# A change to a kernel

A Trainium2 kernel in raw Bass. Each change is traced through the code before it is run; then its result is given, and at the end why.

## The inputs

From the reference program:

~~~python
kernel_name = 'mk_adaln_attn_ffn_d1_seqx_r8_4520e3'
~~~

The reference program's inputs, by name, type and shape:

~~~text
x: float32 [16, 128, 128]
cond_1024: float32 [16, 128]
L0_cond_weight: float32 [128, 128]
L0_attn_w_qkv: float32 [192, 128]
L0_attn_w_proj: float32 [128, 128]
L0_attn_q_gain: float32 [16]
L0_cond2_Wx: float32 [128, 512]
L0_cond2_Wh: float32 [128, 512]
L0_cond2_b: float32 [512]
L0_ffn_clip_x: float32 [1]
L0_ffn_clip_down: float32 [1]
L0_ffn_w_gate: float32 [352, 128]
L0_ffn_w_up: float32 [352, 128]
L0_ffn_w_down: float32 [128, 352]
~~~

## The kernel

This version passes the check below. Parts that the changes do not touch are left out, as marked.

~~~python
from contextlib import ExitStack
import numpy as np
import concourse.bass as bass
from concourse import mybir
ALU = mybir.AluOpType
ACT = mybir.ActivationFunctionType
AX = mybir.AxisListType
F32 = mybir.dt.float32
F16 = mybir.dt.float16
BF16 = mybir.dt.bfloat16
I32 = mybir.dt.int32
P = 128
ROPE_BASE = 10000.0
QMAX = 127.0
MAGIC = 1.5 * 2.0 ** 23
# ... lines 16 to 19 left out
def adaln_attention_lstm_ffn(nc, xT, condT, cond_w, w_qkv, w_proj, q_gain, Wx, Wh, b, clip_x,
                             clip_down, w_gate, w_up, w_down, rope, outT):
    D, B, S = xT.shape
    HEADS = q_gain.shape[0]
    HD = D // HEADS
    KV = (w_qkv.shape[0] - D) // (2 * HD)
    REP = HEADS // KV
    NQKV = w_qkv.shape[0]
    NQK = (HEADS + KV) * HD
    GROUP = 64
    GATES = Wx.shape[1] // P
    I = w_gate.shape[0]
    IC = -(-I // P)
    I_LAST = I - (IC - 1) * P
    STACK = 32
    assert D == P and S == P and HD == 8 and REP == 4 and KV == 4
    TOK = B * S
    QUAD = 4 * S
    NQUAD = TOK // QUAD
    BANK_STEPS = 512 // (GATES * B)
    ROWS = STACK
    BLOCKS = S // ROWS
    BODY = ROWS
    with ExitStack() as ctx:
        def sb(name, shape, dt):
            return ctx.enter_context(nc.sbuf_tensor(name, shape, dt))
        def sem(name):
            return ctx.enter_context(nc.semaphore(name))
        bank = [ctx.enter_context(nc.psum_tensor(f"bank{i}", [P, 512], F32)) for i in range(8)]
        xT_sb = sb("xT_sb", [P, B, S], F32)
        cond_sb = sb("cond_sb", [P, B], F32)
        condw_sb = sb("condw_sb", [P, D], F32)
        w_nat = sb("w_nat", [P, 3, D], F32)
        gain_sb = sb("gain_sb", [P, HEADS], F32)
        wx_sb = sb("wx_sb", [P, GATES * P], F32)
        wh_sb = sb("wh_sb", [P, GATES * P], F32)
        bias_sb = sb("bias_sb", [1, GATES * P], F32)
        clip_sb = sb("clip_sb", [P, 2], F32)
        ffn_nat = sb("ffn_nat", [P, 3, 3 * P], F32)
        rope_sb = sb("rope_sb", [P, 2, HD], F32)
        ident_f = sb("ident_f", [P, P], F32)
# ... lines 61 to 64 left out
        row_sel = sb("row_sel", [P, REP, ROWS], F32)
        row_one = sb("row_one", [P, ROWS], F32)
# ... lines 67 to 71 left out
        demod = sb("demod", [P, B], F32)
        rs_tmp = sb("rs_tmp", [P, B * (HEADS + KV)], F32)
        rs_x = sb("rs_x", [P, B * (HEADS + KV)], F32)
        rms = sb("rms", [P, B * (HEADS + KV)], F32)
        mod_x = sb("mod_x", [P, B, S], F32)
        modT = sb("modT", [P, B, S], F32)
        qkv = sb("qkv", [P, B, NQKV], F32)
        sq_rot = sb("sq_rot", [P, 2 * B * NQK], F32)
        sq, rot = sq_rot[:, 0:B * NQK], sq_rot[:, B * NQK:2 * B * NQK]
# ... lines 81 to 87 left out
        v_all = mod_x[:, :, :].rearrange("p b (g e) -> p b g e", g=KV)
        yT_sb = sb("yT_sb", [P, 2, P], F32)
        recip = sb("recip", [P, 2, KV], F32)
        y_tok = sb("y_tok", [P, B, KV * HD], F32)
        y_sq = sb("y_sq", [P, B, KV * HD], F32)
        y_sum = sb("y_sum", [P, B], F32)
        rms_y = sb("rms_y", [P, 3, B], F32)
# ... lines 95 to 101 stand in the diff
        tw_b = sb("tw_b", [P, 3, D], BF16)
        tw_q = sb("tw_q", [P, 3, D], F32)
        tw_r = sb("tw_r", [P, 3, D], BF16)
        tw_s = sb("tw_s", [P, 6], BF16)
        tw_i = sb("tw_i", [P, 6], F32)
        gain_n = sb("gain_n", [P, HEADS], F32)
# ... lines 108 to 118 left out
        wmax = sb("wmax", [P, 4], F32)
        wexp = sb("wexp", [P, 4], I32)
        fmax = sb("fmax", [P, 3, 3], F32)
        fscale = sb("fscale", [P, 3, 3], F32)
        finv = sb("finv", [P, 3, 3], F32)
        fq_f = sb("fq_f", [P, 3, 3 * P], F32)
        fq = sb("fq", [P, 3, 3 * P], BF16)
# ... lines 126 to 132 left out
        h_ffn = sb("h_ffn", [P, IC, TOK], F32)
        h_max = sb("h_max", [P, NQUAD * IC], F32)
        hid_max = sb("hid_max", [P, S // BANK_STEPS], F32)
        kT_rows = h_ffn[:, 0:2, :].rearrange("p k t -> p (k t)").bitcast(F16).rearrange("p (b g k) -> p b g k", b=B, g=KV)
# ... lines 137 to 145 left out
        ld_x = [sem(f"ld_x{i}") for i in range(NQUAD)]
        ld_cond = sem("ld_cond")
        ld_tern = sem("ld_tern")
        ld_small = sem("ld_small")
        ld_lstm = sem("ld_lstm")
        ld_ffn = sem("ld_ffn")
        consts = sem("consts")
        pads = sem("pads")
# ... lines 154 to 159 left out
        lin_ready = sem("lin_ready")
        modT_ready = sem("modT_ready")
        tern_ready = sem("tern_ready")
# ... lines 163 to 168 left out
        rotated = sem("rotated")
        hi_ready = sem("hi_ready")
        factor_ready = sem("factor_ready")
        scaled = sem("scaled")
        finv_ready = sem("finv_ready")
# ... lines 174 to 183 left out
        twp_ready = sem("twp_ready")
        demod_read = sem("demod_read")
        wpT_psum = sem("wpT_psum")
        wpT_ready = sem("wpT_ready")
        v_pads = sem("v_pads")
# ... lines 189 to 195 stand in the diff
        inverted = sem("inverted")
        y_ready = sem("y_ready")
# ... lines 198 to 204 left out
        ynT_ready = sem("ynT_ready")
# ... lines 206 to 208 left out
        wmax_ready = sem("wmax_ready")
        wmax_all = sem("wmax_all")
# ... lines 211 to 220 left out
        ffn_q = sem("ffn_q")
# ... lines 222 to 236 left out
        h_done = sem("h_done")
        hmaxed = sem("hmaxed")
        hclip = sem("hclip")
        hq_ready = sem("hq_ready")
# ... lines 241 to 246 stand in the diff
        SUM_AT = Y_AT + 4
        HEADS_AT = SUM_AT + B - 4
        RMS_AT = HEADS_AT + 1
        TURN_AT = RMS_AT + 2
        YNT_AT, PROJ_AT = TURN_AT + 1, TURN_AT + 1
        RESIDUAL_AT = PROJ_AT + REP
        SLOTS = RESIDUAL_AT + 1
        RSQ = 11
        def head_rows(g):
# ... lines 256 to 269 stand in the diff
            sp.dma_start(clip_sb[:, 1:2], clip_down.partition_broadcast(P)).then_inc(ld_small, 16)
# ... lines 271 to 277 stand in the diff
                sp.dma_start(ffn_nat[0:I_LAST, m, (IC - 1) * P:IC * P], w[(IC - 1) * P:I, :]).then_inc(ld_ffn, 16)
            sp.dma_start(ffn_nat[:, 2, 0:I], w_down).then_inc(ld_ffn, 16)
            for c in range(NQUAD):
                sp.wait_ge(out_ready, c + 1)
                sp.dma_start(outT[:, c * QUAD:(c + 1) * QUAD], out_sb[:, c % 2, :]).then_inc(stored[c], 16)
            for c in range(NQUAD):
                sp.wait_ge(stored[c], 16)
        @block.gpsimd
        def _(gp):
# ... lines 287 to 296 left out
            for j in range(REP):
                rows = slice(ROWS * j, ROWS * (j + 1))
                nc.gpsimd.affine_select(out=mask_rows[rows, :, :], in_=mask_rows[rows, :, :], compare_op=ALU.is_ge,
                                        fill=MASKED, base=0, pattern=[[0, KV], [-1, ROWS]],
                                        channel_multiplier=1).then_inc(consts, 1)
                gp.wait_ge(consts, 5 + j)
            nc.gpsimd.affine_select(out=mask_cols[:, :, :, :], in_=mask_cols[:, :, :, :], compare_op=ALU.is_ge, fill=MASKED,
                                    base=0, pattern=[[ROWS, BLOCKS], [0, HEADS], [1, ROWS]],
# ... lines 305 to 324 stand in the diff
                for bt in range(half * B // 2, (half + 1) * B // 2, 2):
                    ins = nc.gpsimd.tensor_tensor(rot4[:, bt:bt + 2, :, :], qk[:, bt:bt + 2, :, :],
# ... lines 327 to 332 stand in the diff
            for t, k in ((wh_sb, 1.0), (wx_sb, H_SCALE)):
                for part, f in ((slice(0, GATE_ORDER_IFO * P), 0.5), (slice(GATE_ORDER_IFO * P, GATES * P), 1.0)):
                    nc.gpsimd.tensor_scalar(t[:, part], t[:, part], factor, k * f, ALU.mult, ALU.mult).then_inc(scaled, 1)
            gp.wait_ge(scaled, 4)
            nc.gpsimd.tensor_scalar(wh_hi[:, :], wh_sb[:, :], 1.0, 1.0, ALU.mult, ALU.mult).then_inc(scaled, 1)
            gp.wait_ge(scaled, 5)
            nc.gpsimd.tensor_tensor(wh_lo[:, :], wh_sb[:, :], wh_hi[:, :], ALU.subtract).then_inc(scaled, 1)
            gp.wait_ge(scaled, 6)
            for part, f in ((slice(0, GATE_ORDER_IFO * P), 0.5), (slice(GATE_ORDER_IFO * P, GATES * P), 1.0)):
                nc.gpsimd.tensor_scalar(bias_sb[:, part], bias_sb[:, part], factor[0:1], H_SCALE * f, ALU.mult,
# ... lines 343 to 361 stand in the diff
                nc.gpsimd.tensor_tensor(y_sq[:, bs, :], y_tok[:, bs, :], y_tok[:, bs, :], ALU.mult).then_inc(y_sq_ready, 1)
            def scale_block(k, first):
                gp.wait_ge(rms_ready, k + 1)
                if not first:
                    gp.wait_ge(ynT_psum, k)
                nc.gpsimd.tensor_tensor(yn_tok[:, :, :], y_tok[:, :, :],
                                        rms_y[:, 2, :].unsqueeze(2).broadcast_to([P, B, KV * HD]), ALU.mult).then_inc(yn_ready, 1)
            def attend_block(k, first):
                for bt in range(B):
                    if bt % 4 == 2 and bt > 4:
                        square_quad(k, bt // 4 - 1)
# ... lines 373 to 378 stand in the diff
                gp.wait_ge(hclip, c + 1)
                tok = slice(c * QUAD, (c + 1) * QUAD)
                nc.gpsimd.tensor_scalar(hq[:, :, tok], h_ffn[:, :, tok], 1.0, -MAGIC, ALU.mult, ALU.add).then_inc(hq_ready, 1)
        @block.scalar
        def _(ac):
            def transposed_weights():
                ac.wait_ge(ternT_psum, 1)
# ... lines 386 to 391 stand in the diff
                                     bank[4 + n % 4][:, 0:2 * NQKV].rearrange("p (b c) -> p b c", b=2),
                                     ACT.Copy).then_inc(qkv_ready, 1)
                if n % 4 == 3:
                    half = slice((n // 4) * B // 2, (n // 4 + 1) * B // 2)
# ... lines 396 to 402 stand in the diff
                nc.scalar.activation(k_stack[:, bs, :, 0:HD], rot4[:, bs, HEADS:, :], ACT.Copy)
# ... lines 404 to 415 stand in the diff
                    ac.wait_ge(scores, BLOCKS * bt - BLOCKS)
                src = bank[c][:, 0:5 * P // 2].bitcast(F16).rearrange("p (j q) -> p j q", j=5)
                for g in range(KV):
                    nc.scalar.activation(kT_rows[head_rows(g), bt, g, :], src[head_rows(g), REP, :], ACT.Copy)
                nc.scalar.activation(qT[:, c, :, :, :], src[:, 0:REP, :].rearrange("p j (k q) -> p k j q", k=BLOCKS),
                                     ACT.Copy).then_inc(qkT_ready, 1)
# ... lines 422 to 488 left out
            for c in range(NQUAD):
                for k in range(IC):
                    n, rows = c * IC + k, (P if k < IC - 1 else I_LAST)
# ... lines 492 to 497 left out
            for c in range(NQUAD):
                tok = slice(c * QUAD, (c + 1) * QUAD)
                nc.scalar.activation(h_ffn[:, :, tok], h_ffn[:, :, tok], ACT.Copy, scale=xscale[:, 5:6],
                                     bias=MAGIC).then_inc(hrounded, 1)
        @block.tensor
        def _(pe):
            pe.wait_ge(consts, CONSTS)
            pe.wait_ge(sq_ready, 1)
# ... lines 506 to 514 stand in the diff
                ins = nc.tensor.transpose(bank[2][:, c * D:(c + 1) * D], tw[:, c, :], ident_f[:, :])
            ins.then_inc(ternT_psum, 1)
            pe.wait_ge(twp_ready, 4)
            pe.wait_ge(demod_read, 1)
            for j in range(REP):
                ins = nc.tensor.transpose(bank[3][:, j * D:(j + 1) * D], twp[:, j, :, :, :].rearrange("p r g e -> p (r g e)"), ident_f[:, :])
            ins.then_inc(wpT_psum, 1)
            pe.wait_ge(ternT_ready, 1)
            for n in range(B // 2):
# ... lines 524 to 529 stand in the diff
                                           start=True, stop=True)
                ins.then_inc(qkv_psum, 1)
            def transpose_stacks(bt, c, first):
# ... lines 533 to 536 left out
                for j in range(REP):
                    ins = nc.tensor.transpose(out[:, j, :], q_stack[:, bt, j, :, :], ident_h[:, :])
                ins.then_inc(qkT_psum, 1)
            def score_rows(bt, c, first):
                pe.wait_ge(qkT_ready, bt + 1)
                for k in range(BLOCKS):
# ... lines 543 to 548 left out
                    ins = nc.tensor.matmul(out[:, :, ROWS * k:keys], ident_b[:, :], mask_rows[:, :, :], start=False,
                                           stop=True, skip_group_check=True)
                    ins.then_inc(scores, 1)
            def query_stacks(bt, c, first):
# ... lines 553 to 556 left out
                for j in range(REP):
                    nc.tensor.matmul(out[:, :, j, :], q_stack[:, bt, j, :, :].rearrange("p g e -> p (g e)"), ident_h[:, :],
                                     start=(j == 0), stop=True, skip_group_check=True)
                for k in range(BLOCKS):
                    ins = nc.tensor.matmul(out[:, k, :, :], m_stack[:, c, k, :, :].rearrange("p g e -> p (g e)"),
# ... lines 562 to 568 stand in the diff
                    bt = 2 * i + c
                    if halves == 2 and c == 1:
# ... lines 571 to 598 left out
            def weigh_values(k, bt, c, first):
# ... lines 600 to 605 left out
                for g in range(KV):
                    ins = nc.tensor.matmul(bank[5 + 2 * c][head_rows(g), 0:P], v_all[:, bt, g, :],
                                           probs[:, c, g * P:(g + 1) * P], start=True, stop=True,
                                           tile_position=(0, STACK * g))
                ins.then_inc(pv_done, 1)
            def turn_batch(k, bt, c, first):
# ... lines 612 to 616 left out
                    pe.wait_ge(rsq, RSQ * k)
                nc.tensor.transpose(bank[6][:, 0:P], yT_sb[:, c, :], ident_f[:, :]).then_inc(turned, 1)
# ... lines 619 to 624 stand in the diff
                pe.wait_ge(yn_ready, k + 1)
                for quad in range(NQUAD):
                    ins = nc.tensor.transpose(bank[7][:, quad * P:(quad + 1) * P],
                                              yn_tok[:, 4 * quad:4 * quad + 4, :].rearrange("p b e -> p (b e)"), ident_f[:, :])
                ins.then_inc(ynT_psum, 1)
            def project(k, j, first):
                if j == 0:
                    pe.wait_ge(ynT_ready, k + 1)
                    if not first:
# ... lines 634 to 641 stand in the diff
                if s < B:
                    score_cols(k, s, s % 2, first and s < 2)
# ... lines 644 to 650 left out
                if s == TURN_AT:
                    turn_block(k)
                if PROJ_AT <= s < PROJ_AT + REP:
                    project(k, s - PROJ_AT, first)
# ... lines 655 to 661 stand in the diff
                if piece < GATES:
                    nc.tensor.matmul(out, bias_sb[:, g * P:(g + 1) * P], ones_row[:, 0:BANK_STEPS * B],
                                     start=(piece == 0), stop=False, skip_group_check=True)
                else:
                    ins = nc.tensor.matmul(out, wx_sb[:, g * P:(g + 1) * P],
# ... lines 667 to 747 left out
            for c in range(NQUAD):
# ... lines 749 to 753 left out
                for k in range(IC):
                    rows = P if k < IC - 1 else I_LAST
                    ins = nc.tensor.matmul(bank[2 + c % 2][:, :], fqT[0:rows, 2, k, :],
                                           hq[0:rows, k, c * QUAD:(c + 1) * QUAD], start=(k == 0),
                                           stop=(k == IC - 1))
                ins.then_inc(down_psum, 1)
        @block.vector
        def _(v):
            V = nc.vector
            done = [0]
            def then(ins):
# ... lines 765 to 798 stand in the diff
            V.tensor_tensor(condw_sq[:, :], condw_sb[:, :], condw_sb[:, :], ALU.mult).then_inc(sq_ready, 1)
            for r in range(NQUAD):
                v.wait_ge(ld_x[r], 16)
                V.tensor_tensor(mod_x[:, 4 * r:4 * r + 4, :], xT_sb[:, 4 * r:4 * r + 4, :],
                                ysT[:, 4 * r:4 * r + 4].unsqueeze(2).broadcast_to([P, 4, S]),
                                ALU.mult).then_inc(modx_ready, 1)
# ... lines 805 to 817 stand in the diff
            then(V.reciprocal(gain_max[:, 1:2], gain_max[:, 0:1]))
            then(V.tensor_scalar(gain_max[:, 2:3], gain_max[:, 0:1], float(np.float32(HD) ** np.float32(-0.5)), None, ALU.mult))
# ... lines 820 to 831 stand in the diff
                V.tensor_tensor(sq4[:, bs, :, H2:HD], qk[:, bs, :, 0:H2],
# ... lines 833 to 857 stand in the diff
                V.tensor_tensor(k_stack[:, bs, :, 2 * HD:3 * HD], rot4[:, bs, HEADS:, :], k_stack[:, bs, :, 0:HD],
                                ALU.subtract).then_inc(dve, 1)
                done[0] += 2
# ... lines 861 to 876 stand in the diff
                V.tensor_reduce(neg_max[:, bt, k * KV:(k + 1) * KV],
                                bank[2 + k][:, 0:KV * keys].rearrange("p (g k) -> p g k", g=KV),
                                AX.X, ALU.max, negate=True).then_inc(maxed, 1)
# ... lines 880 to 885 left out
            def lower_parts(bt, c):
                v.wait_ge(max_hi, bt + 1)
                V.tensor_tensor(m_stack[:, c, :, :, 3 * HD + 1], neg_max[:, bt, :].rearrange("p (k g) -> p k g", k=BLOCKS),
                                m_stack[:, c, :, :, 3 * HD],
                                ALU.subtract).then_inc(max_lo, 1)
            def max_step(bt, c, before, first):
                for k in range(BLOCKS):
                    maxima(bt, k)
                    if before and k == 1:
                        upper_parts(bt - 1, 1 - c, first)
# ... lines 896 to 905 stand in the diff
            max_step(3, 1, True, False)
            with v.Fori(2, B // 2) as i:
# ... lines 908 to 956 left out
            def attend(k, s, first=False):
# ... lines 958 to 967 left out
                if s == RESIDUAL_AT:
                    v.wait_ge(proj_psum, k + 1)
# ... lines 970 to 977 stand in the diff
                v.wait_ge(gates_done, t + 1)
                V.scalar_tensor_tensor(out=prod[:, :], in0=G[:, now, 0:2 * B], scalar=1.0, in1=G[:, now, 3 * B:5 * B],
                                       op0=ALU.add, op1=ALU.mult).then_inc(products, 1)
                v.wait_ge(products, t + 1)
                V.scalar_tensor_tensor(out=G[:, nxt, 4 * B:5 * B], in0=prod[:, B:2 * B], scalar=0.5, in1=prod[:, 0:B],
                                       op0=ALU.mult, op1=ALU.add).then_inc(cell, 1)
# ... lines 984 to 1016 left out
            V.tensor_scalar(gu_scale[:, :, :], fscale[:, 0:2, :], xscale[:, 0:1], None, ALU.mult).then_inc(gu_scales, 1)
            for c in range(NQUAD):
                tok = slice(c * QUAD, (c + 1) * QUAD)
                v.wait_ge(xrounded, c + 1)
                V.tensor_scalar(hidden[:, tok], hidden[:, tok], MAGIC + QMAX, MAGIC - QMAX - 1.0, ALU.min, ALU.max).then_inc(xclip, 1)
# ... lines 1022 to 1027 stand in the diff
                    n, rows = c * IC + k, (P if k < IC - 1 else I_LAST)
                    v.wait_ge(silu_done, n + 1)
# ... lines 1030 to 1038 stand in the diff
            for c in range(NQUAD):
                tok = slice(c * QUAD, (c + 1) * QUAD)
                v.wait_ge(hrounded, c + 1)
                V.tensor_scalar(h_ffn[:, :, tok], h_ffn[:, :, tok], MAGIC + QMAX, MAGIC - QMAX - 1.0, ALU.min, ALU.max).then_inc(hclip, 1)
# ... lines 1043 to 1055 left out
def kernel(x, cond_1024, L0_cond_weight, L0_attn_w_qkv, L0_attn_w_proj, L0_attn_q_gain, L0_cond2_Wx, L0_cond2_Wh,
# ... lines 1057 to 1059 left out
    B, S, D = x.shape
# ... lines 1061 to 1079 left out
~~~

## The check

Each version is built for the chip and then run in the instruction-level simulator with its race detector on. The run must end, and the outputs must be finite and agree with the reference within bounds. A version can fail by a data race, a semaphore race, a deadlock, NaN or inf, wrong values, a read of memory that it has not written, or a refusal by the build. The simulator fills memory that was never written with NaN and refuses most reads of bytes that still belong to an earlier tile.

## Change 1, to the kernel above

~~~diff
--- before.py
+++ after.py
@@ -95,7 +95,7 @@
         yn_tok = sb("yn_tok", [P, B, KV * HD], F32)
         ynT = sb("ynT", [P, NQUAD, REP, ROWS], F32)
         twp = sb("twp", [P, REP, 4, KV, HD], F32)
-        wpT = sb("wpT", [P, 4, REP, D], F32)
+        wpT = sb("wpT", [P, REP, D], F32)
         x1T = sb("x1T", [P, S, B], F32)
         tw = sb("tw", [P, 3, D], F32)
         twT = sb("twT", [P, 3, D], F32)
@@ -189,7 +189,6 @@
         probs_ready = sem("probs_ready")
         yT_ready = sem("yT_ready")
         turned = sem("turned")
-        wp_zero = sem("wp_zero")
         v_ready = sem("v_ready")
         scores2 = sem("scores2")
         pv_done = sem("pv_done")
@@ -241,6 +240,7 @@
         down_psum = sem("down_psum")
         out_ready = sem("out_ready")
         stored = [sem(f"stored{i}") for i in range(NQUAD)]
+        LIN_BANKS = (0, 1, 6, 7)
         CONSTS, PADS = 10, 8
         block = ctx.enter_context(nc.Block())
         EXP_AT, PV_AT, YT_AT, TOK_AT, Y_AT = 1, 1, 2, 2, 3
@@ -256,14 +256,14 @@
             return slice(STACK * g, STACK * (g + 1))
         @block.sync
         def _(sp):
+            sp.dma_start(cond_sb[:, :], condT).then_inc(ld_cond, 16)
+            sp.dma_start(condw_sb[:, :], cond_w).then_inc(ld_cond, 16)
+            for r in range(NQUAD):
+                sp.dma_start(xT_sb[:, 4 * r:4 * r + 4, :], xT[:, 4 * r:4 * r + 4, :]).then_inc(ld_x[r], 16)
             sp.wait_ge(consts, 1)
             sp.dma_start(w_nat[:, 0, :], w_qkv[0:P, :]).then_inc(ld_tern, 16)
             sp.dma_start(w_nat[0:NQKV - P, 1, :], w_qkv[P:NQKV, :]).then_inc(ld_tern, 16)
             sp.dma_start(w_nat[:, 2, :], w_proj).then_inc(ld_tern, 16)
-            sp.dma_start(cond_sb[:, :], condT).then_inc(ld_cond, 16)
-            sp.dma_start(condw_sb[:, :], cond_w).then_inc(ld_cond, 16)
-            for r in range(NQUAD):
-                sp.dma_start(xT_sb[:, 4 * r:4 * r + 4, :], xT[:, 4 * r:4 * r + 4, :]).then_inc(ld_x[r], 16)
             sp.dma_start(rope_sb[:, :, :], rope).then_inc(ld_small, 16)
             sp.dma_start(gain_sb[:, :], q_gain.partition_broadcast(P)).then_inc(ld_small, 16)
             sp.dma_start(clip_sb[:, 0:1], clip_x.partition_broadcast(P)).then_inc(ld_small, 16)
@@ -271,7 +271,7 @@
             sp.dma_start(wh_sb[:, :], Wh).then_inc(ld_lstm, 16)
             sp.dma_start(wx_sb[:, :], Wx).then_inc(ld_lstm, 16)
             sp.dma_start(bias_sb[:, :], b.unsqueeze(0)).then_inc(ld_lstm, 16)
-            sp.wait_ge(pads, 5)
+            sp.wait_ge(pads, 6)
             for m, w in enumerate((w_gate, w_up)):
                 sp.dma_start(ffn_nat[:, m, 0:(IC - 1) * P].rearrange("p (c d) -> p c d", c=IC - 1),
                              w[0:(IC - 1) * P, :].rearrange("(c p) d -> p c d", p=P)).then_inc(ld_ffn, 16)
@@ -305,20 +305,12 @@
                                     channel_multiplier=-1).then_inc(consts, 1)
             nc.gpsimd.memset(ones_row[:, :], 1.0).then_inc(consts, 1)
             gp.wait_ge(consts, CONSTS)
-            nc.gpsimd.memset(wpT[:, :, :, :], 0.0).then_inc(wp_zero, 1)
             nc.gpsimd.memset(q_stack[:, :, :, :, 3 * HD:STACK], 0.0).then_inc(pads, 1)
             nc.gpsimd.memset(k_stack[:, :, :, 3 * HD:STACK], 1.0).then_inc(pads, 1)
-            nc.gpsimd.memset(kT_rows[:, :, :, :], 0.0).then_inc(pads, 1)
             nc.gpsimd.memset(m_stack[:, :, :, :, :], 0.0).then_inc(pads, 1)
-            nc.gpsimd.memset(ffn_nat[:, :, :], 1.0).then_inc(pads, 1)
-            gp.wait_ge(pads, 5)
-            nc.gpsimd.memset(h_ffn[:, IC - 1, :], 0.0).then_inc(pads, 1)
             nc.gpsimd.memset(h_max[:, :], 0.0).then_inc(pads, 1)
             nc.gpsimd.memset(gates_sb[:, :, :], 0.0).then_inc(pads, 1)
-            gp.wait_ge(lin_ready, NQUAD)
-            nc.gpsimd.memset(v_all[:, :, :, HD:STACK], 0.0).then_inc(v_pads, 1)
-            gp.wait_ge(v_pads, 1)
-            nc.gpsimd.memset(v_all[:, :, :, HD:HD + 1], 1.0).then_inc(v_pads, 1)
+            nc.gpsimd.memset(ffn_nat[:, :, :], 1.0).then_inc(pads, 1)
             gp.wait_ge(ld_small, 64)
             for half in range(2):
                 gp.wait_ge(qkv_ready, (half + 1) * B // 4)
@@ -327,6 +319,12 @@
                                                   rope_sb[:, 0, :].unsqueeze(1).unsqueeze(1)
                                                   .broadcast_to([P, 2, HEADS + KV, HD]), ALU.mult)
                 ins.then_inc(cos_ready, 1)
+            nc.gpsimd.memset(kT_rows[:, :, :, :], 0.0).then_inc(pads, 1)
+            nc.gpsimd.memset(h_ffn[:, IC - 1, :], 0.0).then_inc(pads, 1)
+            gp.wait_ge(lin_ready, NQUAD)
+            nc.gpsimd.memset(v_all[:, :, :, HD:STACK], 0.0).then_inc(v_pads, 1)
+            gp.wait_ge(v_pads, 1)
+            nc.gpsimd.memset(v_all[:, :, :, HD:HD + 1], 1.0).then_inc(v_pads, 1)
             gp.wait_ge(wmax_ready, 1)
             nc.gpsimd.partition_all_reduce(wmax[:, 1:2], wmax[:, 0:1], P, bass.bass_isa.ReduceOp.max).then_inc(wmax_all, 1)
             gp.wait_ge(factor_ready, 1)
@@ -343,19 +341,6 @@
                                         ALU.mult).then_inc(scaled, 1)
             gp.wait_ge(scaled, 8)
             nc.gpsimd.tensor_scalar(h0_f[:, :], cond_sb[:, :], H_SCALE, 1.0, ALU.mult, ALU.mult).then_inc(lstm_w, 1)
-            gp.wait_ge(finv_ready, 1)
-            fq9 = fq_f[:, :, :].rearrange("p m (c d) -> p m c d", c=3)
-            fw9 = ffn_nat[:, :, :].rearrange("p m (c d) -> p m c d", c=3)
-            for m in range(3):
-                for c in range(3):
-                    ins = nc.gpsimd.tensor_scalar(fq9[:, m, c, :], fw9[:, m, c, :], finv[:, m, c:c + 1], MAGIC,
-                                                  ALU.mult, ALU.add)
-            ins.then_inc(ffn_q, 1)
-            gp.wait_ge(ffn_q, 1)
-            nc.gpsimd.tensor_scalar(fq_f[:, :, :], fq_f[:, :, :], MAGIC + QMAX, MAGIC - QMAX - 1.0, ALU.min,
-                                    ALU.max).then_inc(ffn_q, 1)
-            gp.wait_ge(ffn_q, 2)
-            nc.gpsimd.tensor_scalar(fq[:, :, :], fq_f[:, :, :], 1.0, -MAGIC, ALU.mult, ALU.add).then_inc(ffn_q, 1)
             def square_quad(k, quad):
                 gp.wait_ge(y_ready, k * B + 4 * quad + 4)
                 bs = slice(4 * quad, 4 * quad + 4)
@@ -373,6 +358,19 @@
                 square_quad(k, NQUAD - 1)
                 scale_block(k, first)
             attend_block(0, True)
+            gp.wait_ge(finv_ready, 1)
+            fq9 = fq_f[:, :, :].rearrange("p m (c d) -> p m c d", c=3)
+            fw9 = ffn_nat[:, :, :].rearrange("p m (c d) -> p m c d", c=3)
+            for m in range(3):
+                for c in range(3):
+                    ins = nc.gpsimd.tensor_scalar(fq9[:, m, c, :], fw9[:, m, c, :], finv[:, m, c:c + 1], MAGIC,
+                                                  ALU.mult, ALU.add)
+            ins.then_inc(ffn_q, 1)
+            gp.wait_ge(ffn_q, 1)
+            nc.gpsimd.tensor_scalar(fq_f[:, :, :], fq_f[:, :, :], MAGIC + QMAX, MAGIC - QMAX - 1.0, ALU.min,
+                                    ALU.max).then_inc(ffn_q, 1)
+            gp.wait_ge(ffn_q, 2)
+            nc.gpsimd.tensor_scalar(fq[:, :, :], fq_f[:, :, :], 1.0, -MAGIC, ALU.mult, ALU.add).then_inc(ffn_q, 1)
             with gp.Fori(1, BLOCKS) as k:
                 attend_block(k, False)
             for c in range(NQUAD):
@@ -386,6 +384,8 @@
                 nc.scalar.activation(twT[:, :, :], bank[2][:, 0:3 * D].rearrange("p (c d) -> p c d", c=3),
                                      ACT.Copy).then_inc(ternT_ready, 1)
             transposed_weights()
+            ac.wait_ge(wpT_psum, 1)
+            nc.scalar.activation(wpT[:, :, :], bank[3][:, :].rearrange("p (j d) -> p j d", j=REP), ACT.Copy).then_inc(wpT_ready, 1)
             for n in range(B // 2):
                 ac.wait_ge(qkv_psum, n + 1)
                 nc.scalar.activation(qkv[:, 2 * n:2 * n + 2, :],
@@ -396,7 +396,7 @@
                     ac.wait_ge(qkv_ready, n + 1)
                     nc.scalar.activation(sq.rearrange("p (b c) -> p b c", b=B)[:, half, :], qkv[:, half, 0:NQK],
                                          ACT.Square).then_inc(squares, 1)
-            ac.wait_ge(pads, PADS)
+            ac.wait_ge(pads, 2)
             for half in range(2):
                 bs = slice(half * B // 2, (half + 1) * B // 2)
                 ac.wait_ge(rotated, half + 1)
@@ -404,12 +404,7 @@
                 nc.scalar.activation(qs[:, bs, :, 0:HD], rot4[:, bs, 0:HEADS, :], ACT.Copy).then_inc(hi_ready, 1)
                 nc.scalar.activation(k_stack[:, bs, :, HD:2 * HD], rot4[:, bs, HEADS:, :], ACT.Copy)
                 nc.scalar.activation(qs[:, bs, :, 2 * HD:3 * HD], rot4[:, bs, 0:HEADS, :], ACT.Copy).then_inc(hi_ready, 1)
-            ac.wait_ge(wpT_psum, 1)
-            ac.wait_ge(wp_zero, 1)
-            for r in range(4):
-                rows = slice(KV * HD * r, KV * HD * (r + 1))
-                nc.scalar.activation(wpT[rows, r, :, :], bank[3][rows, :].rearrange("p (j d) -> p j d", j=REP),
-                                     ACT.Copy).then_inc(wpT_ready, 1)
+            ac.wait_ge(pads, PADS)
             def stacks_out(bt, c, first):
                 ac.wait_ge(qkT_psum, bt + 1)
                 if not first:
@@ -506,9 +501,7 @@
             nc.tensor.matmul(bank[3][:, 0:B], condw_sq[:, :], ys_sq[:, :], start=True, stop=True).then_inc(demod_sum, 1)
             for r in range(NQUAD):
                 pe.wait_ge(modx_ready, r + 1)
-                if r >= 2:
-                    pe.wait_ge(modT_ready, r - 1)
-                nc.tensor.matmul(bank[r % 2][:, :], condw_sb[:, :], mod_x[:, 4 * r:4 * r + 4, :],
+                nc.tensor.matmul(bank[LIN_BANKS[r]][:, :], condw_sb[:, :], mod_x[:, 4 * r:4 * r + 4, :],
                                  start=True, stop=True).then_inc(lin_ready, 1)
             pe.wait_ge(tern_ready, 1)
             for c in range(3):
@@ -524,6 +517,8 @@
                 pe.wait_ge(modT_ready, n // 2 + 1)
                 if n >= 4:
                     pe.wait_ge(qkv_ready, n - 3)
+                elif 4 + n in LIN_BANKS:
+                    pe.wait_ge(modT_ready, LIN_BANKS.index(4 + n) + 1)
                 for k in range(2):
                     ins = nc.tensor.matmul(bank[4 + n % 4][:, k * NQKV:(k + 1) * NQKV], modT[:, 2 * n + k, :],
                                            twT[:, 0:2, :].rearrange("p c d -> p (c d)")[:, 0:NQKV],
@@ -562,7 +557,7 @@
                                            ident_h[:, :], start=False, stop=True, skip_group_check=True)
                 ins.then_inc(qall_psum, 1)
             pe.wait_ge(stack_ready, 1)
-            pe.wait_ge(wpT_ready, 4)
+            pe.wait_ge(wpT_ready, 1)
             transpose_stacks(0, 0, True)
             def max_pair(i, first, last, halves=1, second=False):
                 for c in range(2):
@@ -619,6 +614,8 @@
             def sum_heads(k, first):
                 pe.wait_ge(y_squares, NQUAD * k + NQUAD)
                 pe.wait_ge(y_ready, B * k + B)
+                if first:
+                    pe.wait_ge(v_ready, 2)
                 nc.tensor.matmul(bank[6][:, 0:B], row_sel[:, :, :].rearrange("p j q -> p (j q)"), y_sum[:, :], start=True,
                                  stop=True).then_inc(heads_summed, 1)
             def turn_block(k):
@@ -634,8 +631,9 @@
                         pe.wait_ge(x1_ready, k)
                 out = bank[4][:, :].rearrange("p (a r q) -> p a r q", a=NQUAD, r=4)
                 for r in range(4):
-                    ins = nc.tensor.matmul(out[:, :, r, :], wpT[:, r, j, :], ynT[:, :, j, :], start=(j == 0 and r == 0),
-                                           stop=True, skip_group_check=True)
+                    rows = head_rows(r)
+                    ins = nc.tensor.matmul(out[:, :, r, :], wpT[rows, j, :], ynT[rows, :, j, :], start=(j == 0 and r == 0),
+                                           stop=True, tile_position=(STACK * r, 0), skip_group_check=True)
                 if j == REP - 1:
                     ins.then_inc(proj_psum, 1)
             def attend(k, s, first=False):
@@ -655,7 +653,7 @@
             pe.wait_ge(qall_ready, B)
             pe.wait_ge(maxed, BLOCKS * B)
             pe.wait_ge(pads, PADS)
-            pe.wait_ge(v_ready, 2)
+            pe.wait_ge(v_ready, 1)
             def fill_piece(dst, chunk, piece, done=False):
                 g = piece % GATES
                 out = bank[dst][:, :].rearrange("p (s g b) -> p s g b", g=GATES, b=B)[:, :, g, :]
@@ -765,34 +763,18 @@
                 done[0] += 1
                 ins.then_inc(dve, 1)
                 v.wait_ge(dve, done[0])
-            def rsqrt(out, x, tmp):
-                then(V.tensor_scalar(tmp.bitcast(I32), x.bitcast(I32), 1, None, ALU.logical_shift_right))
-                then(V.tensor_scalar(out.bitcast(I32), tmp.bitcast(I32), -1.0, float(0x5F3759DF), ALU.mult, ALU.add))
-                for _ in range(3):
-                    then(V.tensor_tensor(tmp, out, out, ALU.mult))
-                    then(V.scalar_tensor_tensor(out=tmp, in0=tmp, scalar=-0.5, in1=x, op0=ALU.mult, op1=ALU.mult))
-                    then(V.scalar_tensor_tensor(out=out, in0=tmp, scalar=1.5, in1=out, op0=ALU.add, op1=ALU.mult))
-            v.wait_ge(ld_tern, 48)
-            grp = "p c (g e) -> p (c g) e"
-            tb = tw_b[:, :, :].rearrange(grp, e=GROUP)
-            tq = tw_q[:, :, :].rearrange(grp, e=GROUP)
-            tr = tw_r[:, :, :].rearrange(grp, e=GROUP)
-            wide = [P, 6, GROUP]
-            then(V.tensor_copy(tw_b[:, :, :], w_nat[:, :, :]))
-            then(V.tensor_reduce(tw_i[:, :], tb, AX.X, ALU.add, apply_absolute_value=True))
-            then(V.tensor_scalar(tw_s[:, :], tw_i[:, :], 1.0 / GROUP, None, ALU.mult))
-            then(V.tensor_scalar(tw_s[:, :], tw_s[:, :], 1e-8, None, ALU.max))
-            then(V.reciprocal(tw_i[:, :], tw_s[:, :]))
-            then(V.tensor_tensor(tr, tb, tw_i[:, :].unsqueeze(2).broadcast_to(wide), ALU.mult))
-            then(V.tensor_scalar(tq, tr, MAGIC, MAGIC, ALU.add, ALU.subtract))
-            then(V.tensor_scalar(tq, tq, 1.0, -1.0, ALU.min, ALU.max))
-            then(V.tensor_tensor(tr, tq, tw_s[:, :].unsqueeze(2).broadcast_to(wide), ALU.mult))
-            then(V.tensor_tensor(tr, tr, tb, ALU.subtract))
-            then(V.tensor_tensor(tr, tr, tb, ALU.add))
-            V.tensor_copy(tw[:, :, :], tw_r[:, :, :]).then_inc(tern_ready, 1)
-            for r in range(4):
-                V.tensor_copy(twp[:, :, r, :, :].rearrange("p j g e -> p g j e"),
-                              tw_r[:, 2, :].rearrange("p (g j e) -> p g j e", g=KV, j=REP)).then_inc(twp_ready, 1)
+            def side_by_side(one, other):
+                one().then_inc(dve, 1)
+                other().then_inc(dve, 1)
+                done[0] += 2
+                v.wait_ge(dve, done[0])
+            def rsqrt_links(out, x, tmp):
+                return [lambda: V.tensor_scalar(tmp.bitcast(I32), x.bitcast(I32), 1, None, ALU.logical_shift_right),
+                        lambda: V.tensor_scalar(out.bitcast(I32), tmp.bitcast(I32), -1.0, float(0x5F3759DF), ALU.mult, ALU.add)
+                        ] + 3 * [
+                        lambda: V.tensor_tensor(tmp, out, out, ALU.mult),
+                        lambda: V.scalar_tensor_tensor(out=tmp, in0=tmp, scalar=-0.5, in1=x, op0=ALU.mult, op1=ALU.mult),
+                        lambda: V.scalar_tensor_tensor(out=out, in0=tmp, scalar=1.5, in1=out, op0=ALU.add, op1=ALU.mult)]
             v.wait_ge(ld_cond, 32)
             then(V.tensor_scalar(ysT[:, :], cond_sb[:, :], float(np.float32(1.0) / np.sqrt(np.float32(D))), None, ALU.mult))
             then(V.tensor_tensor(ys_sq[:, :], ysT[:, :], ysT[:, :], ALU.mult))
@@ -805,13 +787,38 @@
             v.wait_ge(demod_sum, 1)
             V.tensor_scalar(rs_x[:, 0:B], bank[3][:, 0:B], 1e-8, None, ALU.add).then_inc(demod_read, 1)
             v.wait_ge(demod_read, 1)
-            rsqrt(demod[:, :], rs_x[:, 0:B], rs_tmp[:, 0:B])
-            for r in range(NQUAD):
+            v.wait_ge(ld_tern, 48)
+            grp = "p c (g e) -> p (c g) e"
+            tb = tw_b[:, :, :].rearrange(grp, e=GROUP)
+            tq = tw_q[:, :, :].rearrange(grp, e=GROUP)
+            tr = tw_r[:, :, :].rearrange(grp, e=GROUP)
+            wide = [P, 6, GROUP]
+            links = rsqrt_links(demod[:, :], rs_x[:, 0:B], rs_tmp[:, 0:B])
+            side_by_side(links[0], lambda: V.tensor_copy(tw_b[:, :, :], w_nat[:, :, :]))
+            side_by_side(links[1], lambda: V.tensor_reduce(tw_i[:, :], tb, AX.X, ALU.add, apply_absolute_value=True))
+            side_by_side(links[2], lambda: V.tensor_scalar(tw_s[:, :], tw_i[:, :], 1.0 / GROUP, None, ALU.mult))
+            side_by_side(links[3], lambda: V.tensor_scalar(tw_s[:, :], tw_s[:, :], 1e-8, None, ALU.max))
+            side_by_side(links[4], lambda: V.reciprocal(tw_i[:, :], tw_s[:, :]))
+            side_by_side(links[5], lambda: V.tensor_tensor(tr, tb, tw_i[:, :].unsqueeze(2).broadcast_to(wide), ALU.mult))
+            side_by_side(links[6], lambda: V.tensor_scalar(tq, tr, MAGIC, MAGIC, ALU.add, ALU.subtract))
+            side_by_side(links[7], lambda: V.tensor_scalar(tq, tq, 1.0, -1.0, ALU.min, ALU.max))
+            side_by_side(links[8], lambda: V.tensor_tensor(tr, tq, tw_s[:, :].unsqueeze(2).broadcast_to(wide), ALU.mult))
+            side_by_side(links[9], lambda: V.tensor_tensor(tr, tr, tb, ALU.subtract))
+            side_by_side(links[10], lambda: V.tensor_tensor(tr, tr, tb, ALU.add))
+            V.tensor_copy(tw[:, :, :], tw_r[:, :, :]).then_inc(tern_ready, 1)
+            def modulated(r):
                 v.wait_ge(lin_ready, r + 1)
                 V.tensor_tensor(modT[:, 4 * r:4 * r + 4, :],
-                                bank[r % 2][:, :].rearrange("p (b s) -> p b s", b=4),
+                                bank[LIN_BANKS[r]][:, :].rearrange("p (b s) -> p b s", b=4),
                                 demod[:, 4 * r:4 * r + 4].unsqueeze(2).broadcast_to([P, 4, S]),
                                 ALU.mult).then_inc(modT_ready, 1)
+            modulated(0)
+            modulated(1)
+            for r in range(4):
+                V.tensor_copy(twp[:, :, r, :, :].rearrange("p j g e -> p g j e"),
+                              tw_r[:, 2, :].rearrange("p (g j e) -> p g j e", g=KV, j=REP)).then_inc(twp_ready, 1)
+            modulated(2)
+            modulated(3)
             v.wait_ge(ld_small, 64)
             then(V.tensor_reduce(gain_max[:, 0:1], gain_sb[:, :], AX.X, ALU.max, apply_absolute_value=True))
             then(V.tensor_scalar(gain_max[:, 0:1], gain_max[:, 0:1], 1e-30, None, ALU.max))
@@ -820,12 +827,12 @@
             then(V.tensor_scalar(gain_n[:, :], gain_sb[:, :], gain_max[:, 1:2], None, ALU.mult))
             NH = B * (HEADS + KV) // 2
             HB = B // 2
+            def half(hf):
+                return slice(hf * HB, (hf + 1) * HB), slice(hf * NH, (hf + 1) * NH), slice(hf * NH * HD, (hf + 1) * NH * HD)
             for hf in range(2):
-                bs = slice(hf * HB, (hf + 1) * HB)
-                ns = slice(hf * NH, (hf + 1) * NH)
+                bs, ns, flat = half(hf)
                 v.wait_ge(squares, hf + 1)
-                x, r, tmp = rs_x[:, ns], rms[:, ns], rs_tmp[:, ns]
-                then(V.tensor_reduce(x, sq[:, ns.start * HD:ns.stop * HD].rearrange("p (n e) -> p n e", e=HD), AX.X, ALU.add))
+                then(V.tensor_reduce(rs_x[:, ns], sq[:, flat].rearrange("p (n e) -> p n e", e=HD), AX.X, ALU.add))
                 V.tensor_tensor(sq4[:, bs, :, 0:H2], qk[:, bs, :, H2:HD],
                                 rope_sb[:, 1, 0:H2].unsqueeze(1).unsqueeze(1).broadcast_to([P, HB, HEADS + KV, H2]),
                                 ALU.mult).then_inc(dve, 1)
@@ -833,25 +840,24 @@
                                 rope_sb[:, 1, H2:HD].unsqueeze(1).unsqueeze(1).broadcast_to([P, HB, HEADS + KV, H2]),
                                 ALU.mult).then_inc(dve, 1)
                 done[0] += 2
-                then(V.tensor_scalar(x, x, 1.0 / HD, FP32_EPS, ALU.mult, ALU.add))
-                rsqrt(r, x, tmp)
-                r3 = r.rearrange("p (b h) -> p b h", b=HB)
-                then(V.tensor_tensor(r3[:, :, 0:HEADS], r3[:, :, 0:HEADS],
-                                     gain_n[:, :].unsqueeze(1).broadcast_to([P, HB, HEADS]), ALU.mult))
+            x0, x1 = rs_x[:, half(0)[1]], rs_x[:, half(1)[1]]
+            side_by_side(lambda: V.tensor_scalar(x0, x0, 1.0 / HD, FP32_EPS, ALU.mult, ALU.add),
+                         lambda: V.tensor_scalar(x1, x1, 1.0 / HD, FP32_EPS, ALU.mult, ALU.add))
+            for one, other in zip(*[rsqrt_links(rms[:, ns], rs_x[:, ns], rs_tmp[:, ns]) for ns in (half(0)[1], half(1)[1])]):
+                side_by_side(one, other)
+            r3 = rms[:, :].rearrange("p (b h) -> p b h", b=B)
+            then(V.tensor_tensor(r3[:, :, 0:HEADS], r3[:, :, 0:HEADS],
+                                 gain_n[:, :].unsqueeze(1).broadcast_to([P, B, HEADS]), ALU.mult))
+            for hf in range(2):
+                bs, ns, flat = half(hf)
                 v.wait_ge(cos_ready, hf + 1)
-                flat = slice(hf * NH * HD, (hf + 1) * NH * HD)
                 then(V.tensor_tensor(rot[:, flat], rot[:, flat], sq[:, flat], ALU.add))
                 V.tensor_tensor(rot4[:, bs, :, :], rot4[:, bs, :, :],
-                                r3.unsqueeze(3).broadcast_to([P, HB, HEADS + KV, HD]), ALU.mult).then_inc(rotated, 1)
-                if hf == 0:
-                    v.wait_ge(ld_lstm, 48)
-                    V.tensor_reduce(wmax[:, 0:1], wh_sb[:, :], AX.X, ALU.max, apply_absolute_value=True).then_inc(wmax_ready, 1)
-                else:
-                    v.wait_ge(ld_ffn, 80)
-                    fw = ffn_nat[:, :, :].rearrange("p m (c d) -> p m c d", c=3)
-                    V.tensor_reduce(fmax[:, 0:2, :], fw[:, 0:2, :, :], AX.X, ALU.max, apply_absolute_value=True).then_inc(dve, 1)
-                    V.tensor_reduce(fmax[:, 2, 0:1], ffn_nat[:, 2, 0:I], AX.X, ALU.max, apply_absolute_value=True).then_inc(dve, 1)
-                    done[0] += 2
+                                r3[:, bs, :].unsqueeze(3).broadcast_to([P, HB, HEADS + KV, HD]), ALU.mult).then_inc(rotated, 1)
+            v.wait_ge(v_pads, 2)
+            V.tensor_copy(v_all[:, :, :, 0:HD], qkv[:, :, NQK:NQKV].rearrange("p b (g e) -> p b g e", e=HD)).then_inc(v_ready, 1)
+            for hf in range(2):
+                bs, ns, flat = half(hf)
                 v.wait_ge(rotated, hf + 1)
                 v.wait_ge(hi_ready, 2 * hf + 1)
                 V.tensor_tensor(qs[:, bs, :, HD:2 * HD], rot4[:, bs, 0:HEADS, :], qs[:, bs, :, 0:HD], ALU.subtract).then_inc(dve, 1)
@@ -861,16 +867,6 @@
                 v.wait_ge(dve, done[0])
                 v.wait_ge(hi_ready, 2 * hf + 2)
                 V.tensor_copy(fence[:, hf:hf + 1], gain_n[:, hf:hf + 1]).then_inc(stack_ready, 1)
-            v.wait_ge(wmax_all, 1)
-            then(V.tensor_scalar(wexp[:, 0:1], wmax[:, 1:2].bitcast(I32), 23, None, ALU.logical_shift_right))
-            then(V.tensor_scalar(wexp[:, 0:1], wexp[:, 0:1], -1.0, 266.0, ALU.mult, ALU.add))
-            then(V.tensor_scalar(wexp[:, 0:1], wexp[:, 0:1], 187.0, 20.0, ALU.min, ALU.max))
-            then(V.tensor_scalar(wexp[:, 1:2], wexp[:, 0:1], -1.0, 254.0 - 13.0, ALU.mult, ALU.add))
-            then(V.tensor_scalar(wexp[:, 2:3], wexp[:, 1:2], 23, None, ALU.logical_shift_left))
-            V.tensor_scalar(wexp[:, 3:4], wexp[:, 0:1], 23, None, ALU.logical_shift_left).then_inc(factor_ready, 1)
-            then(V.tensor_copy(fmax[:, 2, 1:3], fmax[:, 2, 0:1].broadcast_to([P, 2])))
-            then(V.tensor_scalar(fscale[:, :, :], fmax[:, :, :], 1.0 / QMAX, None, ALU.mult))
-            V.reciprocal(finv[:, :, :], fscale[:, :, :]).then_inc(finv_ready, 1)
             def maxima(bt, k):
                 keys = ROWS * (k + 1)
                 v.wait_ge(scores, BLOCKS * bt + k + 1)
@@ -896,10 +892,6 @@
                 if before:
                     lower_parts(bt - 1, 1 - c)
             v.wait_ge(pads, PADS)
-            v.wait_ge(v_pads, 2)
-            V.tensor_copy(v_all[:, :, :, 0:HD], qkv[:, :, NQK:NQKV].rearrange("p b (g e) -> p b g e", e=HD)).then_inc(v_ready, 1)
-            then(V.tensor_reduce(row_one[:, :], ident_f[:, :].rearrange("p (j q) -> p q j", j=REP), AX.X, ALU.add))
-            V.tensor_copy(row_sel[:, :, :], row_one[:, :].unsqueeze(1).broadcast_to([P, REP, ROWS])).then_inc(v_ready, 1)
             max_step(0, 0, False, True)
             max_step(1, 1, True, True)
             max_step(2, 0, True, True)
@@ -970,8 +962,34 @@
                     V.tensor_tensor(x1T[:, bass.ds(k * ROWS, ROWS), :].rearrange("p s b -> p b s"),
                                     bank[4][:, :].rearrange("p (b s) -> p b s", b=B),
                                     xT_sb[:, :, bass.ds(k * ROWS, ROWS)], ALU.add).then_inc(x1_ready, 1)
+            def recurrent_scale():
+                v.wait_ge(wmax_all, 1)
+                then(V.tensor_scalar(wexp[:, 0:1], wmax[:, 1:2].bitcast(I32), 23, None, ALU.logical_shift_right))
+                then(V.tensor_scalar(wexp[:, 0:1], wexp[:, 0:1], -1.0, 266.0, ALU.mult, ALU.add))
+                then(V.tensor_scalar(wexp[:, 0:1], wexp[:, 0:1], 187.0, 20.0, ALU.min, ALU.max))
+                then(V.tensor_scalar(wexp[:, 1:2], wexp[:, 0:1], -1.0, 254.0 - 13.0, ALU.mult, ALU.add))
+                then(V.tensor_scalar(wexp[:, 2:3], wexp[:, 1:2], 23, None, ALU.logical_shift_left))
+                V.tensor_scalar(wexp[:, 3:4], wexp[:, 0:1], 23, None, ALU.logical_shift_left).then_inc(factor_ready, 1)
+            def ffn_scales():
+                v.wait_ge(ld_ffn, 80)
+                fw = ffn_nat[:, :, :].rearrange("p m (c d) -> p m c d", c=3)
+                V.tensor_reduce(fmax[:, 0:2, :], fw[:, 0:2, :, :], AX.X, ALU.max, apply_absolute_value=True).then_inc(dve, 1)
+                V.tensor_reduce(fmax[:, 2, 0:1], ffn_nat[:, 2, 0:I], AX.X, ALU.max, apply_absolute_value=True).then_inc(dve, 1)
+                done[0] += 2
+                v.wait_ge(dve, done[0])
+                then(V.tensor_copy(fmax[:, 2, 1:3], fmax[:, 2, 0:1].broadcast_to([P, 2])))
+                then(V.tensor_scalar(fscale[:, :, :], fmax[:, :, :], 1.0 / QMAX, None, ALU.mult))
+                V.reciprocal(finv[:, :, :], fscale[:, :, :]).then_inc(finv_ready, 1)
+            then(V.tensor_reduce(row_one[:, :], ident_f[:, :].rearrange("p (j q) -> p q j", j=REP), AX.X, ALU.add))
+            V.tensor_copy(row_sel[:, :, :], row_one[:, :].unsqueeze(1).broadcast_to([P, REP, ROWS])).then_inc(v_ready, 1)
+            v.wait_ge(ld_lstm, 48)
+            V.tensor_reduce(wmax[:, 0:1], wh_sb[:, :], AX.X, ALU.max, apply_absolute_value=True).then_inc(wmax_ready, 1)
             for s in range(SLOTS):
                 attend(0, s, True)
+                if s == 2:
+                    recurrent_scale()
+                if s == TURN_AT:
+                    ffn_scales()
             def lstm_step(i, t, s):
                 now, nxt = s % 2, (s + 1) % 2
                 G = gates_sb
@@ -1022,6 +1040,12 @@
                 v.wait_ge(xclip, c + 1)
                 V.tensor_scalar(xq[:, tok], hidden[:, tok], -MAGIC, None, ALU.add).then_inc(xq_ready, 1)
             v.wait_ge(gu_scales, 1)
+            def largest(n):
+                c, k = n // IC, n % IC
+                rows = P if k < IC - 1 else I_LAST
+                v.wait_ge(h_done, n + 1)
+                V.tensor_reduce(h_max[0:rows, n:n + 1], h_ffn[0:rows, k, c * QUAD:(c + 1) * QUAD], AX.X, ALU.max,
+                                apply_absolute_value=True).then_inc(hmaxed, 1)
             for c in range(NQUAD):
                 tok = slice(c * QUAD, (c + 1) * QUAD)
                 for k in range(IC):
@@ -1030,9 +1054,9 @@
                     V.scalar_tensor_tensor(out=h_ffn[0:rows, k, tok], in0=bank[3 + 2 * (n % 3)][0:rows, :],
                                            scalar=gu_scale[0:rows, 1, k:k + 1], in1=silu_g[0:rows, n % 2, :],
                                            op0=ALU.mult, op1=ALU.mult).then_inc(h_done, 1)
-                    v.wait_ge(h_done, n + 1)
-                    V.tensor_reduce(h_max[0:rows, n:n + 1], h_ffn[0:rows, k, tok], AX.X, ALU.max,
-                                    apply_absolute_value=True).then_inc(hmaxed, 1)
+                    if n:
+                        largest(n - 1)
+            largest(NQUAD * IC - 1)
             v.wait_ge(hmaxed, NQUAD * IC)
             V.tensor_reduce(amax[:, 4:5], h_max[:, :], AX.X, ALU.max).then_inc(amax_part, 1)
             spread_max(1, 1)
~~~

### Trace

1. The diff in order.
 - `wpT` becomes `[P, REP, D]`, and `wp_zero` is gone.
 - `LIN_BANKS = (0, 1, 6, 7)` is new.
 - SP loads cond and x first, and the ffn loads wait on `pads` 6.
 - GpSimd memsets are reordered. `kT_rows`, `h_ffn[:, IC-1]` and the `v_all` pads move after the cosine products, and the `fq` block moves after `attend_block(0)`.
 - ScalarE fills `wpT` in one copy, and its `pads` wait is split into 2 and PADS.
 - PE: lin banks, an extra qkv wait, `wpT_ready` 1, `v_ready` split, and `project` in four row tiles.
 - VectorE: `side_by_side`, interleaved chains, moved `v_all`, row and scale work, and a delayed `largest`.

2. `pads`, counted. The new order is q_stack 1, k_stack 2, m_stack 3, h_max 4, gates 5, ffn_nat 6, kT_rows 7, h_ffn 8. All eight come from GpSimd, whose queue the Trainium skill gives as strict FIFO. SP's `wait_ge(pads, 6)` covers the `ffn_nat` memset before its DMAs. ScalarE's `wait_ge(pads, 2)` covers the q_stack and k_stack pads, and its writes there go only to columns 0:3*HD. It reaches `kT_rows` only after `wait_ge(pads, PADS)`, where PADS is 8. VectorE takes PADS before `max_step` touches m_stack. The total still fits.

3. Is the removed `gp.wait_ge(pads, 5)` needed between memsets? `kT_rows` is `h_ffn[:, 0:2, :]` and the other memset is `h_ffn[:, 2, :]` with IC = 3, so the bytes are disjoint. Other aliases could stand only in omitted lines.

4. Lin banks. Quads r = 0..3 write banks 0, 1, 6, 7, and demod uses 3. The `modulated(r)` reads use the same table. For qkv, n = 0 and 1 use banks 4 and 5. Bank 6 at n = 2 waits `modT_ready` 3 and bank 7 at n = 3 waits 4. n = 4 on bank 4 waits `qkv_ready` 1, and n = 7 on bank 7 waits 4. By n = 6 `modT_ready` 4 has been taken, so banks 0 and 1 are free for the stacks. Bank 3 is rewritten by the wpT transposes after `demod_read`, and read by ScalarE before `wpT_ready` 1, which PE awaits before the stacks.

5. Can that start stall? PE needs `tern_ready`, then `twp_ready` 4 before qkv. VectorE gives tern after the chain, `modulated(0)` and `(1)` on lin results PE has already issued, then four twp copies, then `modulated(2)` and `(3)`. No edge points back to qkv. ScalarE waits ternT, then wpT, then qkv, in PE's own order. No cycle.

6. The interleaved chains. `rsqrt_links` has 2 + 3*3 = 11 entries, and indices 0..10 pair with eleven weight steps. Each pair touches separate buffers and both increments are awaited. The weight sequence keeps its old order. In the second use, `zip` pairs halves of rms, rs_x and rs_tmp, all disjoint. The rotation products raise `done` by 2 without a wait, and the next `side_by_side` covers them. `r3` over B batches maps its first half to `ns` 0. The `demod` values in `rs_x[:, 0:B]` are finished before reuse.

7. `v_all`. `v_pads` 1 and 2 come after `lin_ready` NQUAD, so mod_x has been read. VectorE copies columns 0:HD after `v_pads` 2. Its source qkv is complete, since `squares` 2 follows ScalarE's wait for every qkv copy. GpSimd reaches those memsets needing only `qkv_ready` and `lin_ready`, both earlier. PE's `v_ready` 1 guards v_all. `row_sel` is increment 2 from the same engine, awaited in `sum_heads` when `first`.

8. Deadlock around the scales. VectorE raises `wmax_ready` after the maxima loop, and GpSimd waits there with all pads already issued. The maxima need PE and ScalarE, which need PADS, already given. `recurrent_scale` at s = 2 waits `wmax_all`, which GpSimd returns without other needs. GpSimd then takes `factor_ready`, scales, and enters `attend_block(0)`. Its `rms_ready` comes at RMS_AT + 1, before `ffn_scales` at TURN_AT = RMS_AT + 2. `finv_ready` is awaited only after `scale_block(0)`. A PE or ScalarE wait on `ffn_q` before `attend(0)` would stall, but lines 667 to 747 are omitted and nothing printed puts one there.

9. Moved inputs. `wh_sb` is reduced after `ld_lstm` 48, and GpSimd rescales it only after `factor_ready`, which follows that reduction through `wmax_all`. `fmax` is reduced after `ld_ffn` 80, and its two increments are now awaited before the broadcast copy. The static `done` counts sit outside the hardware loops.

10. `project` arithmetic. Transposing `twp` gives partitions (r g e), so rows 32r..32r+31 of bank 3 hold the same 32 weight rows for every r, and one full copy fills wpT. ynT partitions are (batch within quad, 32), so `wpT[rows, j, :]` against `ynT[rows, :, j, :]` equals the former zero-padded sum. Output is 4 x 32 = 128 columns at stride slot r. Only j = 0, r = 0 has `start`. It clears the bank's bits, so the other regions overwrite first and accumulate afterwards.

11. Is the row tiling itself safe? Four matmuls at `tile_position=(STACK * r, 0)` target bank 4 on all partitions, with no wait between them. The Trainium skill says different row tiles may not access one PSUM bank at once, and that two TensorE writes from different row tiles of one tiling mode into one bank and quadrant raise a collision. It also says matmuls start and complete in program order, yet packed row tiles overlap. On silicon this is a genuine hazard that the full-K form did not have. Columns are disjoint bytes and all four are issued by one engine, so a detector keyed on bytes or on engine pairs sees order. Whether the simulator models same-engine row-tile collisions is not stated, so this stays open as the main risk. The operands start at partitions 0/32/64/96, matching the tile position.

12. `largest`. n runs 0..NQUAD*IC-1. `largest(n - 1)` waits `h_done` n, already issued, and the final call covers the last. `hmaxed` still reaches NQUAD*IC, and each call uses its own row count.

13. Weighing. Counts, banks and hand-overs all close on printed lines. The riskiest new access is bank 4 in `project`. Its bytes are disjoint between tiles, within a tile accumulation follows PE order, and `proj_psum` on the last matmul precedes the read. A pass is the likelier outcome, with a bank conflict reported for the row tiles as the chief alternative and an unseen `ffn_q` wait behind it.

Verdict before the run: it passes the check (chance of passing: 69 in 100).

### Result

The version failed with a data race.

~~~text
PsumBankConflict: PSUM bank conflict (core 0): PE WRITE(bank4) and the earlier PE WRITE(bank4) both use PSUM bank 4, partitions 0-31, and nothing orders them: the earlier instruction is PE instruction #538 and engine PE is only synchronized with PE instructions through #537. PSUM collision: two Tensor Engine matmuls from different row tiles (stationary operands at SBUF partitions 0 and 32, tiling mode 32x128) write the same PSUM bank quadrant (partitions 0-127 and 0-127) without ordering. The PE array runs different row tiles of one tiling mode concurrently; on trn2 this is NRT error 1004 (PSUM_COLLISION) at 4 or more fp32 columns per matmul and silently wrong sums at 1-2 columns.
Prior Instruction I-1739 :  PE Matmult wait:S[ynT_ready]>=1 out=[dt.float32@bank4_set:[[512, 128], [128, 4], [1, 32]]] in=[dt.float32@ynT_set:[[512, 32], [128, 4], [1, 32]], dt.float32@wpT_set:[[512, 32], [1, 128]]] start_tensor_calc=True stop_tensor_calc=True tile_size=(32, 128) tile_position=(0, 0) 
Current Instruction I-1740 :  PE Matmult out=[dt.float32@bank4_set+32:[[512, 128], [128, 4], [1, 32]]] in=[dt.float32@ynT_set+16384:[[512, 32], [128, 4], [1, 32]], dt.float32@wpT_set+16384:[[512, 32], [1, 128]]] start_tensor_calc=False stop_tensor_calc=True tile_size=(32, 128) tile_position=(32, 0) 
~~~

## Trying a fix

Step 11 found this: instruction #538 (I-1739) is `r` = 0 at `tile_position=(0, 0)`, and I-1740 is `r` = 1 at `(32, 0)`, both on `bank4`. A repair can make each row tile's first write wait for the previous tile's completion; grouping by `r` leaves three waits per block.

~~~diff
--- before.py
+++ after.py
@@ -190,4 +190,5 @@
         yT_ready = sem("yT_ready")
         turned = sem("turned")
+        row_tile_done = sem("row_tile_done")
         v_ready = sem("v_ready")
         scores2 = sem("scores2")
@@ -625,16 +626,20 @@
                                               yn_tok[:, 4 * quad:4 * quad + 4, :].rearrange("p b e -> p (b e)"), ident_f[:, :])
                 ins.then_inc(ynT_psum, 1)
-            def project(k, j, first):
-                if j == 0:
+            def project(k, r, first):
+                if r == 0:
                     pe.wait_ge(ynT_ready, k + 1)
                     if not first:
                         pe.wait_ge(x1_ready, k)
+                else:
+                    pe.wait_ge(row_tile_done, 3 * k + r)
                 out = bank[4][:, :].rearrange("p (a r q) -> p a r q", a=NQUAD, r=4)
-                for r in range(4):
-                    rows = head_rows(r)
+                rows = head_rows(r)
+                for j in range(REP):
                     ins = nc.tensor.matmul(out[:, :, r, :], wpT[rows, j, :], ynT[rows, :, j, :], start=(j == 0 and r == 0),
                                            stop=True, tile_position=(STACK * r, 0), skip_group_check=True)
-                if j == REP - 1:
+                if r == 3:
                     ins.then_inc(proj_psum, 1)
+                else:
+                    ins.then_inc(row_tile_done, 1)
             def attend(k, s, first=False):
                 if s < B:
~~~

Each call now stays in one row tile, and calls 1 to 3 wait for counts 3k+1 to 3k+3, raised by the preceding call. The next block's first tile follows `x1_ready`. The single `start` still precedes every write, and each slot sums `j` in the old order. One semaphore replaces the removed `wp_zero`. The remaining risk is a later fault hidden by this stop, such as a left-out wait on `ffn_q` or an alias. Chance of passing: 80 in 100.

The patched version passed the check.

The pass confirms that the waits on `row_tile_done` close the conflict and that no further fault shows in the check; the patched version was not run on a chip. This cures the fault with only the order that the four tiles need. The small `wpT` and its single copy stay, while the overlap between row tiles is given up. Printed lines show no other place to mend: `weigh_values` shares its banks between column tiles only, at row 0.

## Why change 1 failed

The deciding rule is in the Trainium skill's PSUM page: different row tiles of one tiling mode may not write one bank and quadrant at the same time, and software must order them; queue order is not enough. Before the change, `wpT[:, r, j, :]` against `ynT[:, :, j, :]` contracted over all 128 partitions, so every matmul used the one full row tile. A chip would be harmed: each matmul writes 4 x 32 = 128 columns.

The trace in hindsight. Step 11 stated the right rule and the right lines, then left them open with "a detector keyed on bytes or on engine pairs sees order". That was assumed. The rule that step 11 quotes names two TensorE writes, so one issuing engine and disjoint columns close nothing. The PSUM page measures the case at 4 or more columns, and steps 10 and 11 had the numbers: 128 columns, all quadrants, no wait.

Step 10's "overwrite first and accumulate afterwards" needs the same missing order: the clearing by `start=(j == 0 and r == 0)` is itself in row tile 0 and could overlap the other tiles. Step 13's "Counts, banks and hand-overs all close on printed lines" is false for bank 4 in `project`.

Step 7 also omitted `gp.wait_ge(ld_small, 64)` from what GpSimd needs; SP issues those loads before its `pads` wait, so no cycle follows. Step 8's conditional `ffn_q` stall was not met in the patched version, which keeps the moved `fq` block.

To carry over. When a full-height matmul is split into row tiles by `tile_position`, check whether tiles with different row starts write the same PSUM bank and quadrant without a wait; disjoint columns and one issuing engine do not make that safe.
